# Expert-mixed depthwise block, two deformable convolution layers, two distance layers

A Trainium2 kernel in raw Bass, and a series of changes to it. Each change is traced through the code, then its result is given.

One SBUF arena holds every SBUF buffer at hand-placed columns, so regions such as `XB`, `GRP`, `XC`, `YA` and `OFFB` overlap earlier or later data, and only semaphores order the five engines. After the expert-mixed block, each of two deformable layers stores the padded image `XA` to `rows_d` and `xa_d`, reloads shifted rows into `XC`, and computes offsets with tensor-engine matmuls in 11 groups. The scalar engine stages the offsets at `offc`, and the sync engine stores them to `off_d` and reloads them as four blocks in `OFFB`. Four row blocks of nine taps are then sampled: the scalar engine makes tents, the vector engine and GpSimd fill the `grp` buffers, and the tensor engine contracts. The normalised result in `YA` is added back into `XA` in eight chunks counted by `s_xa`, and two distance layers follow.

## The inputs

The reference program's inputs, by name, type and shape:

~~~text
x: float32 [8, 16, 64, 64]
L0_conv_gn_w: float32 [16]
L0_conv_gn_b: float32 [16]
L0_conv_gate_w: float32 [16, 16]
L0_conv_gate_b: float32 [16]
L0_conv_upd_w: float32 [16, 16]
L0_conv_upd_b: float32 [16]
L1_conv_w1: float32 [96, 16]
L1_conv_g1: float32 [96]
L1_conv_b1: float32 [96]
L1_conv_m1: float32 [96]
L1_conv_v1: float32 [96]
L1_conv_wd: float32 [96, 1, 3, 3]
L1_conv_g2: float32 [96]
L1_conv_b2: float32 [96]
L1_conv_m2: float32 [96]
L1_conv_v2: float32 [96]
L1_conv_we: float32 [8, 16, 96]
L1_conv_g3: float32 [16]
L1_conv_b3: float32 [16]
L1_conv_m3: float32 [16]
L1_conv_v3: float32 [16]
L1_conv_wr: float32 [8, 16]
L1_conv_br: float32 [8]
L2_conv_w1: float32 [16, 16, 3, 3]
L2_conv_b1: float32 [16]
L2_conv_ow1: float32 [18, 16, 3, 3]
L2_conv_ob1: float32 [18]
L2_conv_g1: float32 [16]
L2_conv_be1: float32 [16]
L2_conv_w2: float32 [16, 16, 3, 3]
L2_conv_b2: float32 [16]
L2_conv_ow2: float32 [18, 16, 3, 3]
L2_conv_ob2: float32 [18]
L2_conv_g2: float32 [16]
L2_conv_be2: float32 [16]
L3_conv_centers1: float32 [16, 144]
L3_conv_gamma1: float32 [16]
L3_conv_beta1: float32 [16]
L3_conv_centers2: float32 [16, 144]
L3_conv_gamma2: float32 [16]
L3_conv_beta2: float32 [16]
~~~

## The kernel

This version passes the check below. Parts that the changes do not touch are left out, as marked.

~~~python
from contextlib import ExitStack
import numpy as np
import concourse.bass as bass
from concourse import mybir
F32 = mybir.dt.float32
I32 = mybir.dt.int32
BF16 = mybir.dt.bfloat16
ALU = mybir.AluOpType
ACT = mybir.ActivationFunctionType
AX = mybir.AxisListType
P = 128
B, C, H, W = 8, 16, 64, 64
N = H * W
CH = 512
NCH = N // CH
PIECE = N // 4
CR = CH // W
HID, NT = 96, B * 96 // P
E = 8
K = 9
PW = W + 2
PADN = PW * PW
XW = W + 4
XN = XW * XW
BLK = 16
BR = H // BLK
BPX = BR * W
HB = 5 * XW
OR = 6
OG, OLAST = H // OR, H % OR
OM = OR * 2 * K
OK = (OR + 2) * C
EPS = 1e-5
D2_EPS = 1e-12
REACH = 67
SPAN = REACH + 1
NG = 5
VEC = {}
# ... lines 39 to 44 left out
NVEC = sum(w for _, w in VEC.values())
WREP = {}
# ... lines 47 to 50 left out
NWREP = sum(w for _, w in WREP.values())
CONST = {}
# ... lines 53 to 55 left out
NCONST = sum(w for _, w in CONST.values())
# ... lines 57 to 59 left out
    def put(name, value):
        o, w = CONST[name]
        c[:, o:o + w] = value
# ... lines 63 to 74 left out
def build(nc, x, const, entries, vectors, weights, offset_weights, out):
    with ExitStack() as ctx:
        SIZE = 53200
        arena = ctx.enter_context(nc.sbuf_tensor("arena", [P, SIZE], F32))
        taken = [0]
        def place(width, at=None):
            if at is None:
                at = taken[0]
                taken[0] += width
            assert at + width <= SIZE, (at, width)
            return at
        def ap(at, dims, p0=0, pn=P):
            return bass.AP(arena, at + p0 * SIZE, [[SIZE, pn]] + [list(d) for d in dims])
        def cols(at, n, p0=0, pn=P):
            return ap(at, [[1, n]], p0, pn)
        CON = place(NCONST)
        VE = place(NVEC)
        WR = place(NWREP)
        def con(name, i=0, n=None):
            o, w = CONST[name]
            return cols(CON + o + i, w if n is None else n)
        def vec(name, i=0, n=1, pn=P):
            o, _ = VEC[name]
            return cols(VE + o + i, n, 0, pn)
        SMALL = place(720)
        small_at = [SMALL]
        def small(n):
            small_at[0] += n
            assert small_at[0] <= SMALL + 720
            return small_at[0] - n
        MATS = place(2 * P + 2 * NT * P + K * P)
        W_GATE, W_UPD, W_HID = MATS, MATS + P, MATS + 2 * P
        W_OUT = W_HID + NT * P
        W_DIAG = W_OUT + NT * P
        LATE = MATS - WREP["we"][1]
        W_SAMP = place(K * P, LATE)
        ZERO = place(CH // 2, W_SAMP + K * P)
        W_OFF = place(3 * OM, ZERO + CH // 2)
        LATE_END = W_OFF + 3 * OM
        BIG = taken[0]
        T_HID = [place(N) for _ in range(NT)]
        T_PAD = [place(PADN) for _ in range(4)]
        XIN = place(N)
        XA = T_PAD[0]
        XB = LATE_END
        GRP = XB + 2 * C * HB
        GN_ = C * W
        assert GRP + 3 * NG * C * W <= XA
        YA = BIG
        OFFB = XA + XN
        XC = GRP + 3 * NG * C * W - (OG + 1) * B * XW
        assert XC >= T_HID[4]
        TXY = OFFB + 2 * K * BPX
        TROW = 3 * W
        TT = TXY + 6 * K * W
        TMP = TT + 3 * 9 * W
        ST = TMP + 3 * GN_
        YB = ST + 3 * GN_
        place(0, YB + GN_)
        EARLY = 3
        def offc(g_):
            return ST + g_ * CH if g_ < EARLY else GRP + NG * GN_ + (g_ - EARLY) * CH
        assert EARLY * OR >= BLK and offc(OG + 1) <= XC
        PROJ = T_PAD[3] + PADN - 2 * CH
        xa_d = nc.dram_tensor("padded_image", [B, C, XN], F32, kind="Internal").ap()
        rows_d = nc.dram_tensor("padded_image_by_rows", [XW, C, B, XW], F32, kind="Internal").ap()
        off_d = nc.dram_tensor("offsets", [H, 2 * K, B, W], F32, kind="Internal").ap()
        y_d = nc.dram_tensor("sampled", [C, BR, B * BLK, W], F32, kind="Internal").ap()
        flag_d = nc.dram_tensor("reach", [P, 2 * K], F32, kind="Internal").ap()
        psum = ctx.enter_context(nc.psum_tensor("psum", [P, 8, CH], F32))
        def ps(bank, off, n, pn=P):
            return psum[0:pn, bank, off:off + n]
        def ap_ps(bank, dims):
            return bass.AP(psum, bank * CH, [[8 * CH, P]] + [list(d) for d in dims])
        def sem(name):
            return ctx.enter_context(nc.semaphore(name))
# ... lines 151 to 174 left out
        s_prod, s_padd = sem("depthwise_products_by_scalar"), sem("depthwise_sums_by_gpsimd")
        s_proj, s_projn = sem("projection_ready"), sem("projection_normed")
        s_xa = sem("layer_result_in_padded_image")
        s_sw = sem("sample_weights_ready")
        s_rd = sem("padded_rows_stored")
        s_ow = sem("offset_weights_loaded")
        s_xc = [sem(f"rows_image_loaded_{h}") for h in range(2)]
        s_oc, s_oe = sem("offset_products_ready"), sem("offsets_written")
        s_xd = sem("padded_image_stored")
# ... lines 184 to 205 left out
        AHEAD = 3
        STEPS = BR * K
        block = ctx.enter_context(nc.Block())
        ORDER = [0, 4, 5, 1, 2, 3]
        PADBUF = {0: 0, 4: 3, 5: 2, 1: 1, 2: 0, 3: 1}
        BY_VECTOR, BY_TENSOR, BY_GPSIMD = [0, 1, 2, 3], 4, 5
        HALF = N // 2
        PROD = T_HID[3]
        STAT, MV, GV, NC_ = small(6 * NCH), small(4), small(4), small(4)
        ROUT, ROUTL = small(NT * E), small(NT * E)
        KO = small(NT * C)
        BN = small(4 * NT)
        BV = small(2 * NT + 1)
        S3, B3 = small(1), small(1)
        WDS = small(NT * K)
        XS = small(1)
        FMAX = small(2 * K)
        COUNT = small(1)
        ENTRY = small(6)
        LAST = small(1)
        C2 = small(2)
        T0, T1, T2, T3, T4, T5 = T_HID
        FSEL, FW = GRP, GRP + P
        FO = FW + P
        FTY, FTX, FROW, FACC = (FO + (2 + i) * BPX for i in range(4))
        FALL = TXY
        FKEY = FALL + P * 2 * K
        FHIT = FKEY + K * BLK
        FATTR = FHIT + K * BLK
        FREACH = FATTR + 6 * K * BLK
        FNUMBER = FREACH + 2 * K * BLK
        FTAP = FNUMBER + K * BLK
        SQ3 = BIG
        HS3 = SQ3 + XN
        V3 = HS3 + PW * W
        D3 = V3 + N
        XP3 = D3 + N
        W_DT = [place(K * P, OFFB), place(K * P, OFFB + K * P)]
        OUT3 = V3
        assert XP3 + XN <= XA and OFFB == XA + XN
        def xa_rows(ch):
            return ap(XA + (ch * CR + 2) * XW + 2, [[XW, CR], [1, W]])
        def pad_rows(buf, row, col):
            return ap(buf + row * PW + col, [[PW, CR], [1, W]])
        def loaded(eng, at, low, high):
            return eng.value_load(cols(at, 1, 0, 1).bitcast(I32), min_val=low, max_val=high)
        def neighbours(u, dy, dx, j, i):
            return ap(XB + u * C * HB + (dy + j) * XW + dx + i, [[HB, C], [1, W]])
        def tent(dx, m):
            return ap(TT + (dx * 9 + m) * W, [[0, C], [1, W]])
        def grp(dx, g):
            return ap(GRP + (dx * NG + g) * GN_, [[W, C], [1, W]])
        def tent_products(engine, s_):
            dy, dx = divmod(s_, 3)
            at = TXY + dy * 6 * TROW + dx * W
            return engine.tensor_tensor(ap(TT + dx * 9 * W, [[3 * W, 3], [W, 3], [1, W]]),
                                        ap(at, [[TROW, 3], [0, 3], [1, W]]),
                                        ap(at + 3 * TROW, [[0, 3], [TROW, 3], [1, W]]), ALU.mult)
        @block.sync
        def _(sp):
            for i in range(4):
                sp.dma_start(cols(XIN + i * PIECE, PIECE),
                             x.rearrange("b c h w -> (b c) (h w)")[:, i * PIECE:(i + 1) * PIECE]
                             ).then_inc(s_x[i], 16)
            sp.dma_start(cols(CON, NCONST), const).then_inc(s_const, 16)
            sp.dma_start(cols(VE, NVEC), vectors).then_inc(s_vec, 16)
            sp.dma_start(cols(WR, NWREP), weights).then_inc(s_wrep, 16)
            sp.sem_inc(s_ys, 16)
            def image_part(row, end):
                sp.dma_start(xa_d.rearrange("b c n -> (b c) n")[:, row * XW:end * XW],
                             cols(XA + row * XW, (end - row) * XW)).then_inc(s_xd, 16)
            def block_rows(L, r):
                for b in range(B):
                    sp.dma_start(ap(XB + r % 2 * C * HB, [[HB, C], [1, HB]], b * BLK, BLK),
                                 bass.AP(xa_d.tensor, b * C * XN + r * BLK * XW, [[XW, BLK], [XN, C], [1, HB]])
                                 ).then_inc(s_xb[r % 2], 16)
            for L in range(2):
                for h, (ready, row, end) in enumerate(((NCH // 2, 0, H // 2 + 2), (NCH, H // 2 + 2, XW))):
                    sp.wait_ge(s_xa, NCH * L + ready)
                    for b in range(B):
                        sp.dma_start(rows_d[row:end, :, b, :].rearrange("h c x -> c h x"),
                                     ap(XA + row * XW, [[XW, end - row], [1, XW]], b * C, C)).then_inc(s_rd, 16)
                    if h == 0:
                        if L == 0:
                            sp.wait_ge(s_proj, NCH)
                        sp.dma_start(cols(W_OFF, 3 * OM), offset_weights[L]).then_inc(s_ow, 16)
                        image_part(row, end)
                    sp.wait_ge(s_rd, 16 * B * (2 * L + h + 1))
                    g0, g1 = ((0, 4), (4, OG))[h]
                    sp.dma_start(ap(XC + g0 * B * XW, [[B * XW, g1 - g0], [1, B * XW]], 0, OK),
                                 bass.AP(rows_d.tensor, (g0 * OR + 1) * C * B * XW,
                                         [[B * XW, OK], [OR * C * B * XW, g1 - g0], [1, B * XW]])
                                 ).then_inc(s_xc[h], 16)
                sp.wait_ge(s_xd, 32 * L + 16)
                block_rows(L, 0)
                sp.dma_start(cols(XC + OG * B * XW, B * XW, 0, (OLAST + 2) * C),
                             bass.AP(rows_d.tensor, (OG * OR + 1) * C * B * XW,
                                     [[B * XW, (OLAST + 2) * C], [1, B * XW]])).then_inc(s_xc[1], 16)
                def block_offsets(r, done):
                    for b in range(B):
                        sp.dma_start(ap(OFFB + r * 2 * K * W, [[W, 2 * K], [1, W]], b * BLK, BLK),
                                     bass.AP(off_d.tensor, r * BLK * 2 * K * CH + b * W,
                                             [[2 * K * CH, BLK], [CH, 2 * K], [1, W]])).then_inc(done, 16)
                for n, (g0, g1, rows_) in enumerate(((0, EARLY, OR), (EARLY, 7, OR), (7, OG, OR), (OG, OG + 1, OLAST))):
                    sp.wait_ge(s_oe, (OG + 1) * L + g1)
                    sp.dma_start(bass.AP(off_d.tensor, g0 * OM * CH,
                                         [[CH, rows_ * 2 * K], [OM * CH, g1 - g0], [1, CH]]),
                                 ap(offc(g0), [[CH, g1 - g0], [1, CH]], 0, rows_ * 2 * K)
                                 ).then_inc(s_od[n > 0], 16)
                    if n == 0:
                        sp.wait_ge(s_od[0], 16 * (L + 1))
                        block_offsets(0, s_ob[0])
                        image_part(H // 2 + 2, XW)
                        sp.wait_ge(s_xd, 32 * (L + 1))
                        block_rows(L, 1)
                sp.wait_ge(s_od[1], 48 * (L + 1))
                for r in range(1, BR):
                    block_offsets(r, s_ob[1])
                for r in range(BR):
                    if r < BR - 2:
                        sp.wait_ge(s_gv, K * (r + 1) + STEPS * L + AHEAD)
                        sp.wait_ge(s_gp, K * (r + 1) + STEPS * L + AHEAD)
                        block_rows(L, r + 2)
                    if r == BR - 1:
                        sp.wait_ge(s_am, L + 1)
# ... lines 331 to 350 left out
        def _(dve):
            v = nc.vector
            count = [0]
            def link(ins):
                count[0] += 1
                ins.then_inc(s_v, 1)
                dve.wait_ge(s_v, count[0])
            def channel_stats(src, arrived, count_, shift=None):
                for ch in range(NCH):
                    if ch % 2 == 0:
                        dve.wait_ge(arrived[ch // 2], count_)
                    ins = v.bn_stats(cols(STAT + 6 * ch, 6), cols(src + ch * CH, CH))
                link(ins)
                link(v.bn_aggr(cols(MV, 2), cols(STAT, 6 * NCH)))
                if shift is not None:
                    link(v.tensor_tensor(cols(MV, 1), cols(MV, 1), shift, ALU.add))
                v.scalar_tensor_tensor(cols(MV + 1, 1), cols(MV, 1), cols(MV, 1), cols(MV + 1, 1), ALU.mult,
                                       ALU.add).then_inc(s_stat, 1)
# ... lines 369 to 385 left out
            def by_image(at, name, width):
                o, _ = CONST["same_image"]
                return v.tensor_tensor(ap(at, [[width, B], [1, width]]),
                                       ap(WR + WREP[name][0], [[0, B], [1, width]]),
                                       ap(CON + o, [[C, B], [0, width]]), ALU.mult)
# ... lines 391 to 432 left out
            def diagonals(t):
                v.tensor_tensor(ap(W_DIAG, [[P, K], [1, P]]), ap(CON + CONST["ident"][0], [[0, K], [1, P]]),
                                ap(WDS + t * K, [[1, K], [0, P]]), ALU.mult).then_inc(s_diag, 1)
# ... lines 436 to 440 left out
            def mix_experts():
                link(v.tensor_tensor(ap(W_OUT, [[E * C, NT], [C, E], [1, C]]),
                                     ap(WR + WREP["we"][0], [[E * C, NT], [C, E], [1, C]]),
                                     ap(ROUT, [[E, NT], [1, E], [0, C]]), ALU.mult))
                v.tensor_reduce(ap(KO, [[C, NT], [1, C]]), ap(W_OUT, [[E * C, NT], [1, C], [C, E]]), AX.X,
                                ALU.add).then_inc(s_ko, 1)
            mix_experts()
            for t in BY_VECTOR:
                buf, dst = T_PAD[PADBUF[t]], T_HID[t]
                shifted = lambda dy, dx: ap(buf + dy * PW + dx, [[PW, H], [1, W]])
                full = ap(dst, [[W, H], [1, W]])
                dve.wait_ge(s_relu, NCH * (ORDER.index(t) + 1))
# ... lines 453 to 461 left out
            dve.wait_ge(s_dwv, len(BY_VECTOR))
            v.memset(cols(XA, 2 * XW + 2), 0.0)
            v.memset(ap(XA + 3 * XW - 2, [[XW, H], [1, 4]]), 0.0)
            link(v.memset(cols(XA + (H + 2) * XW + 2, XN - (H + 2) * XW - 2), 0.0))
            for ch in range(NCH):
                dve.wait_ge(s_projn, ch + 1)
                v.tensor_tensor(xa_rows(ch), ap(PROJ + (ch % 2) * CH, [[W, CR], [1, W]]),
                                ap(XIN + ch * CH, [[W, CR], [1, W]]), ALU.add).then_inc(s_xa, 1)
            def sample_weights(L):
                if L == 0:
                    v.memset(cols(ZERO, CH // 2), 0.0).then_inc(s_z, 1)
                v.tensor_tensor(ap(W_SAMP, [[8, K * C], [1, 8]]),
                                ap(WR + WREP[f"sw{L}"][0], [[1, K * C], [0, 8]]),
                                ap(CON + CONST["px8"][0], [[0, K * C], [1, 8]]), ALU.mult).then_inc(s_sw, 1)
            def reach(L):
                dve.wait_ge(s_ob[1], 16 * B * (BR - 1) * (L + 1))
                v.tensor_reduce(cols(FMAX, 2 * K), ap(OFFB, [[W, 2 * K], [2 * K * W, BR], [1, W]]), AX.XY, ALU.max,
                                apply_absolute_value=True).then_inc(s_am, 1)
            def sample_row(L, r, u):
                base = count[0]
                count[0] = base + r * ROW_LINKS
                for s_ in range(K):
                    dy, dx = divmod(s_, 3)
                    step = r * K + (s_ + STEPS * L)
                    if s_ == 0:
                        dve.wait_ge(s_tn, r * 3 + (3 * BR * L + 1))
                        dve.wait_ge(s_gp, step + 1)
                        tent_products(v, 0).then_inc(s_t0, 1)
                        dve.wait_ge(s_t0, r + (BR * L + 1))
                    else:
                        if (u, s_) == (0, 1):
                            dve.wait_ge(s_od[1], 48 * (L + 1))
                        dve.wait_ge(s_tg, r * (K - 1) + ((K - 1) * BR * L + s_))
                    dve.wait_ge(s_tr, step + 1)
                    def product(m, dst):
                        j, i = divmod(m, 3)
                        return v.tensor_tensor(dst, neighbours(u, dy, dx, j, i), tent(dx, m), ALU.mult)
                    t0, t1 = ap(TMP, [[W, C], [1, W]]), ap(TMP + GN_, [[W, C], [1, W]])
                    product(0, grp(dx, 0))
                    product(1, t1)
                    product(2, grp(dx, 1))
                    dve.wait_ge(s_gv, step + AHEAD)
                    product(3, t0)
                    link(product(4, grp(dx, 2)))
                    v.tensor_tensor(grp(dx, 0), grp(dx, 0), t1, ALU.add)
                    link(v.tensor_tensor(grp(dx, 1), grp(dx, 1), t0, ALU.add))
                    link(product(5, t0))
                    v.tensor_tensor(grp(dx, 2), grp(dx, 2), t0, ALU.add).then_inc(s_gv, 1)
                count[0] = base
            ROW_LINKS = 3 * K
            def far_link(ins, last=False):
                ins.then_inc(s_fc, 1)
                if last:
                    dve.wait_ge(s_fc, dve.snap(far_chain) + 1)
                dve.reg_add(far_chain, far_chain, 1)
                if not last:
                    dve.wait_ge(s_fc, dve.snap(far_chain))
# ... lines 519 to 522 left out
            def far_block(L):
# ... lines 524 to 557 left out
                def tent_before_relu(dst, off, i):
                    far_link(v.tensor_scalar(cols(dst, BPX), cols(off, BPX), -1.0, step_at(i + 1), ALU.mult, ALU.add))
                    far_link(v.scalar_tensor_tensor(cols(dst, BPX), cols(off, BPX), step_at(i - 1), cols(dst, BPX),
                                                    ALU.subtract, ALU.min))
# ... lines 562 to 576 left out
                with dve.If(far_y > 1):
                    for first, end in ((SPAN - far_y, SPAN - 1), (SPAN + 2, SPAN + far_y + 1)):
                        with dve.Fori(first, end) as j:
                            row_of_neighbours(j, [(SPAN - 1, SPAN + 2)])
                with dve.If(far_x > 1):
# ... lines 582 to 610 left out
            def distance_weights(L):
                o = WR + WREP[f"dt{L}"][0]
                link(v.tensor_scalar(cols(o, K * C), cols(o, K * C), -2.0, None, ALU.mult))
                v.tensor_tensor(ap(W_DT[L], [[P, K], [C, B], [1, C]]), ap(o, [[C, K], [0, B], [1, C]]),
                                ap(CON + CONST["same_image"][0], [[0, K], [C, B], [0, C]]),
                                ALU.mult).then_inc(s_dw3, 1)
                link(v.tensor_tensor_reduce(cols(TMP, K * C), cols(WR + WREP[f"cn{L}"][0], K * C),
                                            cols(WR + WREP[f"cn{L}"][0], K * C), 1.0, 0.0, ALU.mult, ALU.add,
                                            cols(C2 + L, 1)))
            def layer2(L):
                sample_weights(L)
                dve.wait_ge(s_sw, L + 1)
                with dve.Fori(0, BR // 2) as pair:
                    for u in range(2):
                        dve.wait_ge(s_xb[u], pair * (16 * B) + 16 * B * (BR // 2 * L + 1))
                        sample_row(L, pair * 2 + u, u)
                count[0] = count[0] + BR * ROW_LINKS
                reach(L)
                far_samples(L)
                channel_stats(YA, s_ya, 16 * (L + 1), vec(f"db{L}"))
                norm_coefficients(1 + L, C, vec(f"dg{L}"), vec(f"dbe{L}"), vec(f"db{L}"))
                for ch in range(NCH):
                    dve.wait_ge(s_nrm, NCH * L + ch + 1)
                    v.tensor_tensor(xa_rows(ch), xa_rows(ch), ap(YA + ch * CH, [[W, CR], [1, W]]),
                                    ALU.add).then_inc(s_xa, 1)
            v.sem_inc(s_gv, AHEAD)
            dve.wait_ge(s_proj, NCH)
            for L in range(2):
                layer2(L)
            def distance(L):
                src = XA if L == 0 else XP3
                dve.wait_ge(s_sq, L + 1)
                sq = lambda dx: ap(SQ3 + XW + 1 + dx, [[XW, PW], [1, W]])
                hs = ap(HS3, [[W, PW], [1, W]])
                link(v.tensor_tensor(hs, sq(0), sq(1), ALU.add))
# ... lines 646 to 648 left out
                for ch in range(NCH):
                    dve.wait_ge(s_dp, NCH * L + ch + 1)
                    v.tensor_scalar(cols(D3 + ch * CH, CH), ps(ch % 8, 0, CH), cols(C2 + L, 1), D2_EPS, ALU.add,
                                    ALU.max).then_inc(s_d2, 1)
                for ch in range(NCH):
# ... lines 654 to 659 left out
                norm_coefficients(3 + L, B, vec(f"gamma{L}"), vec(f"beta{L}"))
            dve.wait_ge(s_xa, 3 * NCH)
            distance_weights(0)
            distance_weights(1)
# ... lines 664 to 670 left out
        def _(act):
            a = nc.scalar
            def deviation(n):
                act.wait_ge(s_var, n + 1)
                a.activation(cols(GV + 3, 1), cols(GV + 2, 1), ACT.Sqrt).then_inc(s_std, 1)
# ... lines 676 to 692 left out
            def hidden(q):
                t = ORDER[q]
                if t == 2:
                    act.wait_ge(s_dwv, 1)
                if t == 3:
                    act.wait_ge(s_dwv, 2)
                for ch in range(NCH):
                    act.wait_ge(s_c1, NCH * q + ch + 1)
                    a.activation(pad_rows(T_PAD[PADBUF[t]], ch * CR + 1, 1), ap_ps(ch % 4, [[W, CR], [1, W]]),
                                 ACT.Relu, bias=cols(BN + NT + t, 1), scale=cols(BN + t, 1)).then_inc(s_relu, 1)
            def depthwise_relu(ch):
                act.wait_ge(s_dw, ch + 1)
                a.activation(cols(T_HID[BY_TENSOR] + ch * CH, CH), ps(4 + ch % 4, 0, CH), ACT.Relu,
                             bias=cols(BN + 3 * NT + BY_TENSOR, 1)).then_inc(s_dwa, 1)
            def products(k):
                t = BY_GPSIMD
                for h in range(2):
                    src = ap(T_PAD[PADBUF[t]] + (h * H // 2 + k // 3) * PW + k % 3, [[PW, H // 2], [1, W]])
                    if k == 0:
                        a.activation(ap(T_HID[t] + h * HALF, [[W, H // 2], [1, W]]), src, ACT.Identity,
                                     bias=cols(BN + 3 * NT + t, 1), scale=cols(WDS + t * K, 1)).then_inc(s_prod, 1)
                    else:
                        if k > 1:
                            act.wait_ge(s_padd, 2 * (k - 2) + h + 1)
                        a.activation(ap(PROD + h * HALF, [[W, H // 2], [1, W]]), src, ACT.Identity,
                                     scale=cols(WDS + t * K + k, 1)).then_inc(s_prod, 1)
# ... lines 719 to 728 left out
            for ch in range(NCH):
                act.wait_ge(s_proj, ch + 1)
                if ch >= 2:
                    act.wait_ge(s_xa, ch - 1)
                a.activation(cols(PROJ + (ch % 2) * CH, CH), ps(ch, 0, CH), ACT.Identity, bias=cols(B3, 1),
                             scale=cols(S3, 1)).then_inc(s_projn, 1)
            def tents(L, r, dy):
                for i in range(3):
                    ins = a.activation(ap(TXY + (dy * 6 + i) * TROW, [[3 * TROW, 2], [1, TROW]]),
                                       ap(OFFB + dy * TROW + r * (2 * K * W), [[K * W, 2], [1, TROW]]), ACT.Abs,
                                       bias=cols(CON + CONST["steps"][0] + SPAN + 1 - i, 1))
                ins.then_inc(s_ab, 1)
                act.wait_ge(s_ab, r * 3 + (dy + 3 * BR * L + 1))
                planes = cols(TXY + dy * 6 * TROW, 6 * TROW)
                a.activation(planes, planes, ACT.Relu, bias=con("columns", 1, 1), scale=-1.0).then_inc(s_tn, 1)
            def finish_row(L, r, ahead):
                for s_ in range(K):
                    dy, dx = divmod(s_, 3)
                    step = r * K + (s_ + STEPS * L)
                    act.wait_ge(s_tr, step + 1 + AHEAD)
                    act.wait_ge(s_cn, step + 1)
                    a.activation(cols(ST + dx * GN_, GN_), ap_ps(2 * dx, [[1, GN_]]), ACT.Copy).then_inc(s_st, 1)
                    if ahead and dx == 2:
                        act.wait_ge(s_tg, r * (K - 1) + ((K - 1) * BR * L + s_))
                        tents(L, r + 1, dy)
                act.wait_ge(s_acc, r + (BR * L + 1))
                act.wait_ge(s_ys, r * 16 + (16 * BR * L + 16))
                a.activation(ap(YB, [[1, 8], [W, C], [8, 8]]), ap_ps(6, [[P, 8], [8, C], [1, 8]]),
                             ACT.Copy).then_inc(s_yb, 1)
            a.sem_inc(s_st, AHEAD)
            a.sem_inc(s_yb, 1)
            for L in range(2):
                for g_ in range(OG + 1):
                    mn = (OR if g_ < OG else OLAST) * 2 * K
                    act.wait_ge(s_oc, g_ + 1 + (OG + 1) * L)
                    a.activation(cols(offc(g_), CH, 0, mn), ps(g_ % 8, 0, CH, mn), ACT.Identity,
                                 bias=vec(f"ob{L}", 0, 1, mn)).then_inc(s_oe, 1)
                    if g_ == 2 * EARLY - 1:
                        act.wait_ge(s_ob[0], 16 * B * (L + 1))
                        for dy in range(3):
                            tents(L, 0, dy)
                act.wait_ge(s_ob[1], 16 * B * (BR - 1) * (L + 1))
                with act.Fori(0, BR - 1) as r:
                    finish_row(L, r, True)
                finish_row(L, BR - 1, False)
                deviation(1 + L)
                act.wait_ge(s_coef, 2 + L)
                for ch in range(NCH):
                    a.activation(cols(YA + ch * CH, CH), cols(YA + ch * CH, CH), ACT.Relu, bias=cols(NC_ + 1, 1),
                                 scale=cols(NC_, 1)).then_inc(s_nrm, 1)
            for L in range(2):
                if L == 0:
                    act.wait_ge(s_xa, 3 * NCH)
                    a.activation(cols(SQ3, XN), cols(XA, XN), ACT.Square).then_inc(s_sq, 1)
                else:
                    act.wait_ge(s_x3, NCH)
                    a.activation(cols(SQ3, XN), cols(XP3, XN), ACT.Square).then_inc(s_sq, 1)
                for ch in range(NCH):
                    act.wait_ge(s_d2, NCH * L + ch + 1)
# ... lines 788 to 790 left out
                if L == 0:
                    act.wait_ge(s_cz, 1)
                    for ch in range(NCH):
                        a.activation(ap(XP3 + (ch * CR + 2) * XW + 2, [[XW, CR], [1, W]]),
                                     ap(D3 + ch * CH, [[W, CR], [1, W]]), ACT.Relu, bias=cols(NC_ + 1, 1),
                                     scale=cols(NC_, 1)).then_inc(s_x3, 1)
                else:
                    for ch in range(NCH):
                        act.wait_ge(s_fin, ch + 1)
                        a.activation(cols(OUT3 + ch * CH, CH), cols(D3 + ch * CH, CH), ACT.Relu,
                                     bias=cols(NC_ + 1, 1)).then_inc(s_res, 1)
        @block.tensor
        def _(pe):
            t_ = nc.tensor
            def group_sums(n, mask):
                pe.wait_ge(s_stat, n + 1)
                t_.matmul(ps(0, 0, 2), con(mask), cols(MV, 2), start=True, stop=True).then_inc(s_grp, 1)
            pe.wait_ge(s_const, 16)
            group_sums(0, "same_pair")
# ... lines 810 to 831 left out
            def hidden(q):
                t = ORDER[q]
                for ch in range(NCH):
                    n = NCH * q + ch
                    if n >= 4:
                        pe.wait_ge(s_relu, n - 3)
                    t_.matmul(ps(ch % 4, 0, CH), cols(W_HID + t * P, P), cols(XIN + ch * CH, CH), start=True,
                              stop=True).then_inc(s_c1, 1)
            def depthwise(chunks):
                for ch in chunks:
                    if ch >= 4:
                        pe.wait_ge(s_dwa, ch - 3)
                    for k in range(K):
                        ins = t_.matmul(ps(4 + ch % 4, 0, CH), cols(W_DIAG + k * P, P),
                                        pad_rows(T_PAD[PADBUF[BY_TENSOR]], ch * CR + k // 3, k % 3),
                                        start=(k == 0), stop=(k == K - 1))
                    ins.then_inc(s_dw, 1)
# ... lines 849 to 860 left out
            for t, done, count_ in ((0, s_dwv, 1), (1, s_dwv, 2), (2, s_dwv, 3), (BY_GPSIMD, s_hid, 1),
                                    (BY_TENSOR, s_hid, 2), (3, s_dwv, 4)):
                pe.wait_ge(done, count_)
                for ch in range(NCH):
                    ins = t_.matmul(ps(ch, 0, CH), cols(W_OUT + t * P, P), cols(T_HID[t] + ch * CH, CH),
                                    start=(t == 0), stop=(t == 3))
                    if t == 3:
                        ins.then_inc(s_proj, 1)
            pe.wait_ge(s_z, 1)
            far_done = pe.alloc_register("far_done_by_tensor")
# ... lines 871 to 873 left out
            for L in range(2):
                def offsets(bank, at, rows_):
                    kn, mn = (rows_ + 2) * C, rows_ * 2 * K
                    for dx in range(3):
                        ins = t_.matmul(ps(bank, 0, CH, mn), cols(W_OFF + dx * OM, mn, 0, kn),
                                        ap(XC + 1 + dx + at, [[XW, B], [1, W]], 0, kn), start=(dx == 0),
                                        stop=(dx == 2))
                    ins.then_inc(s_oc, 1)
                pe.wait_ge(s_ow, 16 * (L + 1))
                for g_ in range(OG + 1):
                    if g_ in (0, 4):
                        h = g_ // 4
                        pe.wait_ge(s_xc[h], 16 * (h + 1) * (L + 1))
                    if g_ >= 8:
                        pe.wait_ge(s_oe, g_ - 7 + (OG + 1) * L)
                    offsets(g_ % 8, g_ * B * XW, OR if g_ < OG else OLAST)
                pe.wait_ge(s_oe, (OG + 1) * (L + 1))
                pe.wait_ge(s_sw, L + 1)
                with pe.Fori(0, BR) as r:
# ... lines 893 to 910 left out
                    def contract(s_):
                        dx = s_ % 3
                        step = r * K + (s_ + STEPS * L)
                        pe.wait_ge(s_st, step + 1 + AHEAD)
                        for i in range(8):
                            ins = t_.matmul(ps(6 + i // 4, (i % 4) * P, P), cols(ST + dx * GN_ + i * P, P),
                                            cols(W_SAMP + s_ * P, P), start=False, stop=False,
                                            skip_group_check=True)
                        ins.then_inc(s_cn, 1)
# ... lines 920 to 928 left out
                def far_block():
                    pe.wait_ge(s_rw, pe.snap(far_done) + 1)
                    pe.reg_add(far_done, far_done, 1)
                    tap = loaded(pe, ENTRY, 0, K - 1)
                    for ax in range(2):
                        ins = t_.matmul(ps(0, ax * BPX, BPX), cols(FSEL, P),
                                        ap(OFFB + ax * K * W + tap * W, [[2 * K * W, BR], [1, W]]), start=(ax == 0),
                                        stop=True, skip_group_check=True)
                    ins.then_inc(s_ro, 1)
                    pe.wait_ge(s_rs, pe.snap(far_done))
                    t_.matmul(ps(1, 0, BPX), cols(FW, P), cols(FACC, BPX), start=True, stop=True).then_inc(s_rp, 1)
                pe.wait_ge(s_yb, BR * (L + 1) + 1)
                pe.wait_ge(s_any, L + 1)
# ... lines 942 to 946 left out
            for L in range(2):
                src, arrived, base = (XA, s_xa, 2 * NCH) if L == 0 else (XP3, s_x3, 0)
                pe.wait_ge(s_dw3, L + 1)
                def taps(ch):
                    pe.wait_ge(arrived, base + min(ch + 2, NCH))
                    for k in range(K):
                        t_.matmul(ps(ch, 0, CH), cols(W_DT[L] + k * P, P),
                                  ap(src + (ch * CR + 1 + k // 3) * XW + 1 + k % 3, [[XW, CR], [1, W]]),
                                  start=(k == 0), stop=False)
                def window_squares(ch):
                    t_.matmul(ps(ch, 0, CH), con("same_image"), cols(V3 + ch * CH, CH), start=False,
                              stop=True).then_inc(s_dp, 1)
                LAG = 4
# ... lines 960 to 970 left out
        def _(pool):
            g = nc.gpsimd
            count = [0]
            def link(ins):
                count[0] += 1
                ins.then_inc(s_g, 1)
                pool.wait_ge(s_g, count[0])
            for buf in T_PAD[:3]:
                g.memset(cols(buf, PADN), 0.0)
            g.memset(cols(T_PAD[3], PADN), 0.0).then_inc(s_padz, 1)
            pool.wait_ge(s_padz, 1)
            for t in (BY_TENSOR, BY_GPSIMD):
                pool.wait_ge(s_relu, NCH * (ORDER.index(t) + 1))
                g.tensor_scalar(cols(T_PAD[PADBUF[t]], PADN), cols(T_PAD[PADBUF[t]], PADN), 6.0, None,
                                ALU.min).then_inc(s_clip_g, 1)
            pool.wait_ge(s_ko, 1)
            g.memset(cols(W_OUT, NT * P), 0.0).then_inc(s_woz, 1)
            pool.wait_ge(s_woz, 1)
            for t in range(NT):
                for p0 in range(0, P, 32):
# ... lines 991 to 994 left out
            for k in range(1, K):
                for h in range(2):
                    n = 2 * (k - 1) + h
                    half = cols(T_HID[BY_GPSIMD] + h * HALF, HALF)
                    pool.wait_ge(s_prod, 2 * k + h + 1)
                    if k > 1:
                        pool.wait_ge(s_padd, n - 1)
                    g.tensor_tensor(half, half, cols(PROD + h * HALF, HALF), ALU.add).then_inc(s_padd, 1)
            pool.wait_ge(s_padd, 2 * (K - 1))
            g.tensor_scalar(cols(T_HID[BY_GPSIMD], N), cols(T_HID[BY_GPSIMD], N), 0.0, 6.0, ALU.max,
                            ALU.min).then_inc(s_hid, 1)
            pool.wait_ge(s_dwa, NCH)
            g.tensor_scalar(cols(T_HID[BY_TENSOR], N), cols(T_HID[BY_TENSOR], N), 6.0, None,
                            ALU.min).then_inc(s_hid, 1)
            g.sem_inc(s_gp, AHEAD)
            for L in range(2):
                with pool.Fori(0, BR // 2) as pair:
                    for u, s_ in ((u, s_) for u in range(2) for s_ in range(K)):
                        r = pair * 2 + u
                        dy, dx = divmod(s_, 3)
                        step = r * K + (s_ + STEPS * L)
                        if s_ == 0:
                            pool.wait_ge(s_xb[u], pair * (16 * B) + 16 * B * (BR // 2 * L + 1))
                            pool.wait_ge(s_t0, r + (BR * L + 1))
                        else:
                            if (u, s_) == (0, 1):
                                pool.wait_ge(s_od[1], 48 * (L + 1))
                            pool.wait_ge(s_tg, r * (K - 1) + ((K - 1) * BR * L + s_))
                        pool.wait_ge(s_tr, step + 1)
                        pool.wait_ge(s_gp, step + AHEAD)
                        if s_ < K - 1:
                            pool.wait_ge(s_gv, step + 2)
                            pool.wait_ge(s_tn, r * 3 + ((s_ + 1) // 3 + 3 * BR * L + 1))
                            tent_products(g, s_ + 1).then_inc(s_tg, 1)
                        else:
                            pool.sem_inc(s_held, 1)
                        t2 = ap(TMP + 2 * GN_, [[W, C], [1, W]])
                        for m, dst in ((6, grp(dx, 3)), (7, t2), (8, grp(dx, 4))):
                            ins = g.tensor_tensor(dst, neighbours(u, dy, dx, m // 3, m % 3), tent(dx, m),
                                                  ALU.mult)
                        ins.then_inc(s_gc, 1)
                        pool.wait_ge(s_gc, step + 1)
                        g.tensor_tensor(grp(dx, 3), grp(dx, 3), t2, ALU.add).then_inc(s_gp, 1)
            pool.wait_ge(s_xa, 3 * NCH)
            g.memset(cols(XP3, XN), 0.0).then_inc(s_cz, 1)
def layout(i):
    f = lambda a: np.ascontiguousarray(np.asarray(a), dtype=np.float32)
    vectors = np.zeros((P, NVEC), np.float32)
    weights = np.zeros((P, NWREP), np.float32)
    offset_weights = np.zeros((2, OK, 3 * OM), np.float32)
    def vec(name, value):
        o, w = VEC[name]
        vectors[:, o:o + w] = value.reshape(P, w)
    def wrep(name, value):
        o, w = WREP[name]
        weights[:, o:o + w] = value.reshape(P, w)
    per_channel = lambda a: np.tile(f(a), B)
# ... lines 1052 to 1058 left out
    by_tile = lambda a: np.tile(f(a), (B,) + (1,) * (f(a).ndim - 1)).reshape(NT, P, -1).transpose(1, 0, 2)
    for name in ("g1", "b1", "m1", "v1", "g2", "b2", "m2", "v2"):
        vec(name, by_tile(i["L1_conv_" + name]))
    vec("wd", by_tile(f(i["L1_conv_wd"]).reshape(HID, K)))
    vec("br", np.tile(f(i["L1_conv_br"]), (P, 1)))
    for n in (0, 1):
        col = np.zeros(P, np.float32)
        col[:OM] = np.tile(f(i[f"L2_conv_ob{n + 1}"]).reshape(K, 2).T.reshape(-1), OR)
        vec(f"ob{n}", col)
    per_image = lambda a: np.tile(f(a), (B, 1))
# ... lines 1069 to 1086 left out
def kernel(**inputs):
# ... lines 1088 to 1094 left out
    args = [nc.dram_tensor(k, a.shape, F32, kind="ExternalInput").ap() for k, a in arrays.items()]
    args.append(nc.dram_tensor("out_0", (B, C, H, W), F32, kind="ExternalOutput").ap())
# ... lines 1097 to 1100 left out
~~~

## The check

Each version is built for the chip and then run in the instruction-level simulator with its race detector on. The run must end, and the outputs must be finite and agree with the reference within bounds. A version can fail by a data race (a PSUM bank conflict among them), a semaphore race, a deadlock, NaN or inf, wrong values, a read of memory that it has not written, or a refusal by the build. The simulator fills memory that was never written with NaN and refuses most reads of bytes that still belong to an earlier tile.

## Change 1, to the kernel above

~~~diff
--- before.py
+++ after.py
@@ -120,10 +120,10 @@
         GRP = XB + 2 * C * HB
         GN_ = C * W
         assert GRP + 3 * NG * C * W <= XA
+        OFFC = GRP
         YA = BIG
         OFFB = XA + XN
-        XC = GRP + 3 * NG * C * W - (OG + 1) * B * XW
-        assert XC >= T_HID[4]
+        XC = OFFB
         TXY = OFFB + 2 * K * BPX
         TROW = 3 * W
         TT = TXY + 6 * K * W
@@ -131,10 +131,6 @@
         ST = TMP + 3 * GN_
         YB = ST + 3 * GN_
         place(0, YB + GN_)
-        EARLY = 3
-        def offc(g_):
-            return ST + g_ * CH if g_ < EARLY else GRP + NG * GN_ + (g_ - EARLY) * CH
-        assert EARLY * OR >= BLK and offc(OG + 1) <= XC
         PROJ = T_PAD[3] + PADN - 2 * CH
         xa_d = nc.dram_tensor("padded_image", [B, C, XN], F32, kind="Internal").ap()
         rows_d = nc.dram_tensor("padded_image_by_rows", [XW, C, B, XW], F32, kind="Internal").ap()
@@ -271,9 +267,6 @@
             sp.dma_start(cols(VE, NVEC), vectors).then_inc(s_vec, 16)
             sp.dma_start(cols(WR, NWREP), weights).then_inc(s_wrep, 16)
             sp.sem_inc(s_ys, 16)
-            def image_part(row, end):
-                sp.dma_start(xa_d.rearrange("b c n -> (b c) n")[:, row * XW:end * XW],
-                             cols(XA + row * XW, (end - row) * XW)).then_inc(s_xd, 16)
             def block_rows(L, r):
                 for b in range(B):
                     sp.dma_start(ap(XB + r % 2 * C * HB, [[HB, C], [1, HB]], b * BLK, BLK),
@@ -289,15 +282,17 @@
                         if L == 0:
                             sp.wait_ge(s_proj, NCH)
                         sp.dma_start(cols(W_OFF, 3 * OM), offset_weights[L]).then_inc(s_ow, 16)
-                        image_part(row, end)
+                    sp.dma_start(xa_d.rearrange("b c n -> (b c) n")[:, row * XW:end * XW],
+                                 cols(XA + row * XW, (end - row) * XW)).then_inc(s_xd, 16)
                     sp.wait_ge(s_rd, 16 * B * (2 * L + h + 1))
                     g0, g1 = ((0, 4), (4, OG))[h]
                     sp.dma_start(ap(XC + g0 * B * XW, [[B * XW, g1 - g0], [1, B * XW]], 0, OK),
                                  bass.AP(rows_d.tensor, (g0 * OR + 1) * C * B * XW,
                                          [[B * XW, OK], [OR * C * B * XW, g1 - g0], [1, B * XW]])
                                  ).then_inc(s_xc[h], 16)
-                sp.wait_ge(s_xd, 32 * L + 16)
-                block_rows(L, 0)
+                    if h == 0:
+                        sp.wait_ge(s_xd, 32 * L + 16)
+                        block_rows(L, 0)
                 sp.dma_start(cols(XC + OG * B * XW, B * XW, 0, (OLAST + 2) * C),
                              bass.AP(rows_d.tensor, (OG * OR + 1) * C * B * XW,
                                      [[B * XW, (OLAST + 2) * C], [1, B * XW]])).then_inc(s_xc[1], 16)
@@ -306,16 +301,16 @@
                         sp.dma_start(ap(OFFB + r * 2 * K * W, [[W, 2 * K], [1, W]], b * BLK, BLK),
                                      bass.AP(off_d.tensor, r * BLK * 2 * K * CH + b * W,
                                              [[2 * K * CH, BLK], [CH, 2 * K], [1, W]])).then_inc(done, 16)
-                for n, (g0, g1, rows_) in enumerate(((0, EARLY, OR), (EARLY, 7, OR), (7, OG, OR), (OG, OG + 1, OLAST))):
+                for n, (g0, g1, rows_) in enumerate(((0, 3, OR), (3, 7, OR), (7, OG, OR), (OG, OG + 1, OLAST))):
                     sp.wait_ge(s_oe, (OG + 1) * L + g1)
                     sp.dma_start(bass.AP(off_d.tensor, g0 * OM * CH,
                                          [[CH, rows_ * 2 * K], [OM * CH, g1 - g0], [1, CH]]),
-                                 ap(offc(g0), [[CH, g1 - g0], [1, CH]], 0, rows_ * 2 * K)
+                                 ap(OFFC + g0 * CH, [[CH, g1 - g0], [1, CH]], 0, rows_ * 2 * K)
                                  ).then_inc(s_od[n > 0], 16)
                     if n == 0:
                         sp.wait_ge(s_od[0], 16 * (L + 1))
+                        sp.wait_ge(s_oc, (OG + 1) * (L + 1))
                         block_offsets(0, s_ob[0])
-                        image_part(H // 2 + 2, XW)
                         sp.wait_ge(s_xd, 32 * (L + 1))
                         block_rows(L, 1)
                 sp.wait_ge(s_od[1], 48 * (L + 1))
@@ -474,7 +469,7 @@
                                 ap(WR + WREP[f"sw{L}"][0], [[1, K * C], [0, 8]]),
                                 ap(CON + CONST["px8"][0], [[0, K * C], [1, 8]]), ALU.mult).then_inc(s_sw, 1)
             def reach(L):
-                dve.wait_ge(s_ob[1], 16 * B * (BR - 1) * (L + 1))
+                dve.wait_ge(s_ob[1], 16 * B * (L + 1))
                 v.tensor_reduce(cols(FMAX, 2 * K), ap(OFFB, [[W, 2 * K], [2 * K * W, BR], [1, W]]), AX.XY, ALU.max,
                                 apply_absolute_value=True).then_inc(s_am, 1)
             def sample_row(L, r, u):
@@ -489,8 +484,6 @@
                         tent_products(v, 0).then_inc(s_t0, 1)
                         dve.wait_ge(s_t0, r + (BR * L + 1))
                     else:
-                        if (u, s_) == (0, 1):
-                            dve.wait_ge(s_od[1], 48 * (L + 1))
                         dve.wait_ge(s_tg, r * (K - 1) + ((K - 1) * BR * L + s_))
                     dve.wait_ge(s_tr, step + 1)
                     def product(m, dst):
@@ -620,6 +613,7 @@
             def layer2(L):
                 sample_weights(L)
                 dve.wait_ge(s_sw, L + 1)
+                dve.wait_ge(s_od[1], 48 * (L + 1))
                 with dve.Fori(0, BR // 2) as pair:
                     for u in range(2):
                         dve.wait_ge(s_xb[u], pair * (16 * B) + 16 * B * (BR // 2 * L + 1))
@@ -761,13 +755,12 @@
                 for g_ in range(OG + 1):
                     mn = (OR if g_ < OG else OLAST) * 2 * K
                     act.wait_ge(s_oc, g_ + 1 + (OG + 1) * L)
-                    a.activation(cols(offc(g_), CH, 0, mn), ps(g_ % 8, 0, CH, mn), ACT.Identity,
+                    a.activation(cols(OFFC + g_ * CH, CH, 0, mn), ps(g_ % 8, 0, CH, mn), ACT.Identity,
                                  bias=vec(f"ob{L}", 0, 1, mn)).then_inc(s_oe, 1)
-                    if g_ == 2 * EARLY - 1:
-                        act.wait_ge(s_ob[0], 16 * B * (L + 1))
-                        for dy in range(3):
-                            tents(L, 0, dy)
-                act.wait_ge(s_ob[1], 16 * B * (BR - 1) * (L + 1))
+                act.wait_ge(s_ob[0], 16 * B * (L + 1))
+                for dy in range(3):
+                    tents(L, 0, dy)
+                act.wait_ge(s_ob[1], 16 * B * (L + 1))
                 with act.Fori(0, BR - 1) as r:
                     finish_row(L, r, True)
                 finish_row(L, BR - 1, False)
~~~

This change stages offsets at `OFFC` in `GRP`, puts `XC` at `OFFB`, issues the first `block_rows` between the image halves, and rearranges waits on `s_od[1]`, `s_oc` and `s_ob`. Two things are to be checked: whether the `s_ob[1]` counts awaited by `reach` and the scalar engine cover every `block_offsets` load they read, and whether second-layer `block_rows` writes `XB` only after overlapping `YA` bytes are consumed.

For `r` = 1, 2 and 3, `block_offsets(r, s_ob[1])` issues 8 loads of 16 each, back to back, so a layer adds 24 × 16 = 384 to `s_ob[1]`. The waits in `reach` and before `act.Fori(0, BR - 1)` now ask for `16 * B * (L + 1)`, which is 128 in the first layer. The Trainium skill's page "DMA: Bandwidth & Descriptors" states that a DMA's engines increment separately, and that DMAs in flight on one semaphore fill each other's count. So 128 can come from a mixture of the 24 loads, and even all of block 1 would leave blocks 2 and 3 uncovered. `finish_row` then runs `tents(L, r + 1, dy)` on blocks 1 to 3 of `OFFB`. The scalar engine's wait is a semaphore race; `reach` comes later, after four sampled rows that need those tents.

`block_rows(1, 0)` now follows `s_xa` at 12, when only `YA` chunks 0 to 3 are known to be read, although `XB` reaches further chunks. That second fault is a data race in the second layer, so the first layer's scalar wait is met before it.

Verdict: it fails with a semaphore race.

Result: the version failed with a semaphore race.

~~~text
SemaphoreRace: Activation (I-3386) waits for semaphore $163 other_rows_offsets_loaded >= 128, which can be met by SP (I-124) (incremented it to 16), SP (I-125) (incremented it to 32), SP (I-126) (incremented it to 48), SP (I-127) (incremented it to 64), SP (I-128) (incremented it to 80), SP (I-129) (incremented it to 96), SP (I-130) (incremented it to 112), SP (I-131) (incremented it to 128) and also by SP (I-128) (incremented it to 80), SP (I-129) (incremented it to 96), SP (I-130) (incremented it to 112), SP (I-131) (incremented it to 128), SP (I-132) (incremented it to 144), SP (I-133) (incremented it to 160), SP (I-134) (incremented it to 176), SP (I-135) (incremented it to 192): on hardware the wait may pass after either.
~~~

## Change 2, to the kernel above

~~~diff
--- before.py
+++ after.py
@@ -120,10 +120,10 @@
         GRP = XB + 2 * C * HB
         GN_ = C * W
         assert GRP + 3 * NG * C * W <= XA
+        OFFC = GRP
         YA = BIG
         OFFB = XA + XN
-        XC = GRP + 3 * NG * C * W - (OG + 1) * B * XW
-        assert XC >= T_HID[4]
+        XC = OFFB
         TXY = OFFB + 2 * K * BPX
         TROW = 3 * W
         TT = TXY + 6 * K * W
@@ -131,10 +131,6 @@
         ST = TMP + 3 * GN_
         YB = ST + 3 * GN_
         place(0, YB + GN_)
-        EARLY = 3
-        def offc(g_):
-            return ST + g_ * CH if g_ < EARLY else GRP + NG * GN_ + (g_ - EARLY) * CH
-        assert EARLY * OR >= BLK and offc(OG + 1) <= XC
         PROJ = T_PAD[3] + PADN - 2 * CH
         xa_d = nc.dram_tensor("padded_image", [B, C, XN], F32, kind="Internal").ap()
         rows_d = nc.dram_tensor("padded_image_by_rows", [XW, C, B, XW], F32, kind="Internal").ap()
@@ -271,9 +267,6 @@
             sp.dma_start(cols(VE, NVEC), vectors).then_inc(s_vec, 16)
             sp.dma_start(cols(WR, NWREP), weights).then_inc(s_wrep, 16)
             sp.sem_inc(s_ys, 16)
-            def image_part(row, end):
-                sp.dma_start(xa_d.rearrange("b c n -> (b c) n")[:, row * XW:end * XW],
-                             cols(XA + row * XW, (end - row) * XW)).then_inc(s_xd, 16)
             def block_rows(L, r):
                 for b in range(B):
                     sp.dma_start(ap(XB + r % 2 * C * HB, [[HB, C], [1, HB]], b * BLK, BLK),
@@ -289,15 +282,17 @@
                         if L == 0:
                             sp.wait_ge(s_proj, NCH)
                         sp.dma_start(cols(W_OFF, 3 * OM), offset_weights[L]).then_inc(s_ow, 16)
-                        image_part(row, end)
+                    sp.dma_start(xa_d.rearrange("b c n -> (b c) n")[:, row * XW:end * XW],
+                                 cols(XA + row * XW, (end - row) * XW)).then_inc(s_xd, 16)
                     sp.wait_ge(s_rd, 16 * B * (2 * L + h + 1))
                     g0, g1 = ((0, 4), (4, OG))[h]
                     sp.dma_start(ap(XC + g0 * B * XW, [[B * XW, g1 - g0], [1, B * XW]], 0, OK),
                                  bass.AP(rows_d.tensor, (g0 * OR + 1) * C * B * XW,
                                          [[B * XW, OK], [OR * C * B * XW, g1 - g0], [1, B * XW]])
                                  ).then_inc(s_xc[h], 16)
-                sp.wait_ge(s_xd, 32 * L + 16)
-                block_rows(L, 0)
+                    if h == 0:
+                        sp.wait_ge(s_xd, 32 * L + 16)
+                        block_rows(L, 0)
                 sp.dma_start(cols(XC + OG * B * XW, B * XW, 0, (OLAST + 2) * C),
                              bass.AP(rows_d.tensor, (OG * OR + 1) * C * B * XW,
                                      [[B * XW, (OLAST + 2) * C], [1, B * XW]])).then_inc(s_xc[1], 16)
@@ -306,16 +301,16 @@
                         sp.dma_start(ap(OFFB + r * 2 * K * W, [[W, 2 * K], [1, W]], b * BLK, BLK),
                                      bass.AP(off_d.tensor, r * BLK * 2 * K * CH + b * W,
                                              [[2 * K * CH, BLK], [CH, 2 * K], [1, W]])).then_inc(done, 16)
-                for n, (g0, g1, rows_) in enumerate(((0, EARLY, OR), (EARLY, 7, OR), (7, OG, OR), (OG, OG + 1, OLAST))):
+                for n, (g0, g1, rows_) in enumerate(((0, 3, OR), (3, 7, OR), (7, OG, OR), (OG, OG + 1, OLAST))):
                     sp.wait_ge(s_oe, (OG + 1) * L + g1)
                     sp.dma_start(bass.AP(off_d.tensor, g0 * OM * CH,
                                          [[CH, rows_ * 2 * K], [OM * CH, g1 - g0], [1, CH]]),
-                                 ap(offc(g0), [[CH, g1 - g0], [1, CH]], 0, rows_ * 2 * K)
+                                 ap(OFFC + g0 * CH, [[CH, g1 - g0], [1, CH]], 0, rows_ * 2 * K)
                                  ).then_inc(s_od[n > 0], 16)
                     if n == 0:
                         sp.wait_ge(s_od[0], 16 * (L + 1))
+                        sp.wait_ge(s_oc, (OG + 1) * (L + 1))
                         block_offsets(0, s_ob[0])
-                        image_part(H // 2 + 2, XW)
                         sp.wait_ge(s_xd, 32 * (L + 1))
                         block_rows(L, 1)
                 sp.wait_ge(s_od[1], 48 * (L + 1))
@@ -620,6 +615,7 @@
             def layer2(L):
                 sample_weights(L)
                 dve.wait_ge(s_sw, L + 1)
+                dve.wait_ge(s_od[1], 48 * (L + 1))
                 with dve.Fori(0, BR // 2) as pair:
                     for u in range(2):
                         dve.wait_ge(s_xb[u], pair * (16 * B) + 16 * B * (BR // 2 * L + 1))
@@ -761,13 +757,12 @@
                 for g_ in range(OG + 1):
                     mn = (OR if g_ < OG else OLAST) * 2 * K
                     act.wait_ge(s_oc, g_ + 1 + (OG + 1) * L)
-                    a.activation(cols(offc(g_), CH, 0, mn), ps(g_ % 8, 0, CH, mn), ACT.Identity,
+                    a.activation(cols(OFFC + g_ * CH, CH, 0, mn), ps(g_ % 8, 0, CH, mn), ACT.Identity,
                                  bias=vec(f"ob{L}", 0, 1, mn)).then_inc(s_oe, 1)
-                    if g_ == 2 * EARLY - 1:
-                        act.wait_ge(s_ob[0], 16 * B * (L + 1))
-                        for dy in range(3):
-                            tents(L, 0, dy)
-                act.wait_ge(s_ob[1], 16 * B * (BR - 1) * (L + 1))
+                act.wait_ge(s_ob[0], 16 * B * (L + 1))
+                for dy in range(3):
+                    tents(L, 0, dy)
+                act.wait_ge(s_ob[1], 16 * B * (L + 1))
                 with act.Fori(0, BR - 1) as r:
                     finish_row(L, r, True)
                 finish_row(L, BR - 1, False)
@@ -1008,6 +1003,7 @@
                             ALU.min).then_inc(s_hid, 1)
             g.sem_inc(s_gp, AHEAD)
             for L in range(2):
+                pool.wait_ge(s_od[1], 48 * (L + 1))
                 with pool.Fori(0, BR // 2) as pair:
                     for u, s_ in ((u, s_) for u in range(2) for s_ in range(K)):
                         r = pair * 2 + u
@@ -1017,8 +1013,6 @@
                             pool.wait_ge(s_xb[u], pair * (16 * B) + 16 * B * (BR // 2 * L + 1))
                             pool.wait_ge(s_t0, r + (BR * L + 1))
                         else:
-                            if (u, s_) == (0, 1):
-                                pool.wait_ge(s_od[1], 48 * (L + 1))
                             pool.wait_ge(s_tg, r * (K - 1) + ((K - 1) * BR * L + s_))
                         pool.wait_ge(s_tr, step + 1)
                         pool.wait_ge(s_gp, step + AHEAD)
~~~

This change stages offsets at `OFFC` in `GRP`, puts `XC` at `OFFB`, issues the first `block_rows` between the image halves, and adds `s_od[1]` waits before the sampling loops. Two things are to be checked: whether every `YA` byte under `XB` has been read before second-layer `block_rows` overwrites it, and whether the scalar engine's `s_ob[1]` wait covers all `OFFB` blocks that `tents` reads in `finish_row`.

`mix_experts` reads 6 × 8 × 16 = 768 columns of `we`, which puts `XB` at `MATS` + 964 and the end of its first half, 16 × 340 = 5440 columns, at `MATS` + 6404. `YA` starts at `MATS` + 2944, so its chunk 4, at `MATS` + 4992, lies inside that half. `block_rows(1, 0)` now follows `s_xa` at 12, which counts only chunks 0 to 3 of the first layer's addition. Chunk 4 may be unread when it is overwritten: a data race, but in the second layer.

In the first layer the sync engine issues 24 loads on `s_ob[1]` without a wait between them, 384 in all. `act.wait_ge(s_ob[1], 16 * B * (L + 1))` asks for 128. The Trainium skill's page "DMA: Bandwidth & Descriptors" states that DMAs in flight on one semaphore fill each other's count, so loads of different blocks can meet it. `tents(L, r + 1, dy)` then reads blocks 1 to 3 of `OFFB`. This semaphore race is met first, because `s_xa` passes 8 only after sampling that needs those tents.

Verdict: it fails with a semaphore race.

Result: the version failed with a semaphore race.

~~~text
SemaphoreRace: Activation (I-3388) waits for semaphore $163 other_rows_offsets_loaded >= 128, which can be met by SP (I-124) (incremented it to 16), SP (I-125) (incremented it to 32), SP (I-126) (incremented it to 48), SP (I-127) (incremented it to 64), SP (I-128) (incremented it to 80), SP (I-129) (incremented it to 96), SP (I-130) (incremented it to 112), SP (I-131) (incremented it to 128) and also by SP (I-128) (incremented it to 80), SP (I-129) (incremented it to 96), SP (I-130) (incremented it to 112), SP (I-131) (incremented it to 128), SP (I-132) (incremented it to 144), SP (I-133) (incremented it to 160), SP (I-134) (incremented it to 176), SP (I-135) (incremented it to 192): on hardware the wait may pass after either.
~~~

## Change 3, to the kernel above

~~~diff
--- before.py
+++ after.py
@@ -271,9 +271,6 @@
             sp.dma_start(cols(VE, NVEC), vectors).then_inc(s_vec, 16)
             sp.dma_start(cols(WR, NWREP), weights).then_inc(s_wrep, 16)
             sp.sem_inc(s_ys, 16)
-            def image_part(row, end):
-                sp.dma_start(xa_d.rearrange("b c n -> (b c) n")[:, row * XW:end * XW],
-                             cols(XA + row * XW, (end - row) * XW)).then_inc(s_xd, 16)
             def block_rows(L, r):
                 for b in range(B):
                     sp.dma_start(ap(XB + r % 2 * C * HB, [[HB, C], [1, HB]], b * BLK, BLK),
@@ -289,14 +286,15 @@
                         if L == 0:
                             sp.wait_ge(s_proj, NCH)
                         sp.dma_start(cols(W_OFF, 3 * OM), offset_weights[L]).then_inc(s_ow, 16)
-                        image_part(row, end)
+                    sp.dma_start(xa_d.rearrange("b c n -> (b c) n")[:, row * XW:end * XW],
+                                 cols(XA + row * XW, (end - row) * XW)).then_inc(s_xd, 16)
                     sp.wait_ge(s_rd, 16 * B * (2 * L + h + 1))
                     g0, g1 = ((0, 4), (4, OG))[h]
                     sp.dma_start(ap(XC + g0 * B * XW, [[B * XW, g1 - g0], [1, B * XW]], 0, OK),
                                  bass.AP(rows_d.tensor, (g0 * OR + 1) * C * B * XW,
                                          [[B * XW, OK], [OR * C * B * XW, g1 - g0], [1, B * XW]])
                                  ).then_inc(s_xc[h], 16)
-                sp.wait_ge(s_xd, 32 * L + 16)
+                sp.wait_ge(s_xd, 32 * (L + 1))
                 block_rows(L, 0)
                 sp.dma_start(cols(XC + OG * B * XW, B * XW, 0, (OLAST + 2) * C),
                              bass.AP(rows_d.tensor, (OG * OR + 1) * C * B * XW,
@@ -315,7 +313,6 @@
                     if n == 0:
                         sp.wait_ge(s_od[0], 16 * (L + 1))
                         block_offsets(0, s_ob[0])
-                        image_part(H // 2 + 2, XW)
                         sp.wait_ge(s_xd, 32 * (L + 1))
                         block_rows(L, 1)
                 sp.wait_ge(s_od[1], 48 * (L + 1))
~~~

This change stores each half of the image to `xa_d` just before that half's `s_rd` wait, and makes the first `block_rows` wait for both halves. Two things are to be checked: whether `s_xd` reaches `32 * (L + 1)` from stores issued before that wait, and whether each store reads `XA` rows already final and overwrites `xa_d` rows that no earlier load still needs.

Each layer now issues two stores that increment `s_xd`, one at `h` = 0 and one at `h` = 1, both ahead of `sp.wait_ge(s_xd, 32 * (L + 1))`. They add 2 × 16, so the total is 32 after the first layer and 64 after the second, exactly what the wait asks for. The same wait before `block_rows(L, 1)` is then already met, and no store stands behind a wait that needs it.

The store at `h` = 0 reads `XA` rows 0 to 33 after `s_xa` reaches 8L + 4. Chunk `ch` writes rows 8ch + 2 to 8ch + 9, so chunks 0 to 3 finish rows 2 to 33. The store at `h` = 1 reads rows 34 to 67 after 8(L + 1), when chunks 4 to 7 have written rows 34 to 65; the rest is border.

In `xa_d`, the second layer's first store follows `s_xa` at 12. The vector engine adds those chunks only after waiting for `s_xb[0]` and `s_xb[1]` at 256, so all four first-layer blocks have been loaded. `block_rows(1, 0)` follows `s_xa` at 16, with all of `YA` read.

Verdict: it passes the check.

Result: the version passed the check.

## Change 4, on top of change 3

~~~diff
--- before.py
+++ after.py
@@ -1005,6 +1005,7 @@
                             ALU.min).then_inc(s_hid, 1)
             g.sem_inc(s_gp, AHEAD)
             for L in range(2):
+                pool.wait_ge(s_od[1], 48 * (L + 1))
                 with pool.Fori(0, BR // 2) as pair:
                     for u, s_ in ((u, s_) for u in range(2) for s_ in range(K)):
                         r = pair * 2 + u
@@ -1014,8 +1015,6 @@
                             pool.wait_ge(s_xb[u], pair * (16 * B) + 16 * B * (BR // 2 * L + 1))
                             pool.wait_ge(s_t0, r + (BR * L + 1))
                         else:
-                            if (u, s_) == (0, 1):
-                                pool.wait_ge(s_od[1], 48 * (L + 1))
                             pool.wait_ge(s_tg, r * (K - 1) + ((K - 1) * BR * L + s_))
                         pool.wait_ge(s_tr, step + 1)
                         pool.wait_ge(s_gp, step + AHEAD)
~~~

This change moves the GpSimd wait on `s_od[1]` from the second sampling step to before each layer's `Fori`. Two things are to be checked: whether `s_od[1]` can reach `48 * (L + 1)` without any GpSimd step of that layer, and whether all vector and GpSimd writes to `grp` buffers overlapping the staged offsets at `offc` stay ordered after the stores to `off_d`.

Three offset stores per layer, `n` = 1, 2 and 3, add 48 to `s_od[1]`. The sync engine issues them after `s_oe` reaches 11L + 7, 11L + 10 and 11L + 11, and its other waits in the layer before them are on `s_xa`, `s_proj` (in the first layer), `s_rd`, `s_od[0]` and `s_xd`. `s_oe` comes from the scalar engine, which waits for `s_oc` and, after group 5, for `s_ob[0]` and its own `s_ab`. The `offsets` matmuls wait for `s_xc`, `s_ow` and `s_oe`. The sync engine's waits on `s_gv` and `s_gp` stand after these stores. None of this needs a GpSimd step of that layer, and all earlier GpSimd work precedes the wait in program order, so no circle closes.

Groups 3 to 10 are staged at `GRP` + 5120 to `GRP` + 9216, which are `grp(1, 0)` to `grp(1, 3)`. The vector engine first writes `grp(1, 0)` at `s_` = 1, behind its own kept wait on `s_od[1]`. GpSimd writes `grp(1, 3)` at `s_` = 1, now behind a wait that precedes all of the layer's steps. Groups 0 to 2 lie in `ST`, outside `grp`. Every overlapping write follows the completed stores.

Verdict: it passes the check.

Result: the version passed the check.
